# A change to a kernel

A Trainium2 kernel in raw Bass. Each change is traced through the code before it is run; then its result is given, and at the end why.

## The kernel

This version passes the check below. Parts that the changes do not touch are left out, as marked.

~~~python
from contextlib import ExitStack
import concourse.bass as bass
from concourse import mybir
F32, F16 = mybir.dt.float32, mybir.dt.float16
I32, U32, U16 = mybir.dt.int32, mybir.dt.uint32, mybir.dt.uint16
ALU = mybir.AluOpType
ACT = mybir.ActivationFunctionType
AX_X = mybir.AxisListType.X
N = 1250
TP = 125
NT = N // TP
D = 768
KD = D // 128
NREL = 3
EP = 125
NBUCKET = NREL * NT
EXPERTS = 8
HID = 384
KH = HID // 128
HEADS = 12
HD = 64
QC = 2 * TP
LAYERS = ((6, 896, "1"), (7, 768, "2"), (6, 768, "3"))
WMAX = 7 * 384
TYPE_ROWS = 35
NODE_COLS = ((0, 418), (418, 416), (834, 416))
BANKS3 = ((0, 512), (512, 512), (1024, 226))
PICKS = {"m0": 1, "m1": 2}
SLOT_TILES = {tag: (n * N + 127 * EXPERTS) // 128 for tag, n in PICKS.items()}
TABLE_COLS = {tag: n + 1 for tag, n in SLOT_TILES.items()}
PACKED_OVER = 4
SPREAD = ((0, 112), (112, TP))
PARTS = 16 * len(SPREAD)
HALF = N // 2
HALVES = 2 * NBUCKET
UNIT = 3
# ... lines 37 to 42 stand in the diff
    EJ = E // EP
    UNITS = E // (UNIT * 128) + HALVES + 1
    ETILES = UNIT * UNITS
    ctx = ExitStack()
    with ctx:
        sems = {}
        def sem(name):
            if name not in sems:
                sems[name] = ctx.enter_context(nc.semaphore(name))
            return sems[name]
        def sb(name, shape, dt=F32, scope=ctx):
            return scope.enter_context(nc.sbuf_tensor(name, shape, dt))
        ident = sb("ident", [128, 128])
        bias_b = sb("bias_b", [128, 896])
        inv_cnt = sb("inv_cnt", [128, NT, NREL])
        dinv = sb("dinv", [128, NT])
        stats = sb("stats", [128, NT, 2, 6])
        meanvar = sb("meanvar", [128, NT, 2])
        rstd = sb("rstd", [128, NT])
        scaled = sb("scaled", [128, NT])
        two_rstd = sb("two_rstd", [128, NT, 2])
        minus_half = sb("minus_half", [128, NT])
        gates = sb("gates", [128, NT, EXPERTS])
        token = sb("token", [128, NT])
        ident16 = sb("ident16", [128, 128], F16)
        one_of = sb("one_of", [128, 128], F16)
        before = sb("before", [128, 128], F16)
        ones_col = sb("ones_col", [128, 2], F16)
        eye8 = sb("eye8", [128, EXPERTS])
        emb_t = sb("emb_t", [128, TYPE_ROWS])
        top_val = sb("top_val", [128, NT, 8])
        top_idx = sb("top_idx", [128, NT, 8], U32)
        top_idx_f = sb("top_idx_f", [128, NT, 8])
        logit = sb("logit", [128, NT, EXPERTS])
        row_max = sb("row_max", [128, 2, NT], F16)
        soft = sb("soft", [128, NT, EXPERTS])
        share = sb("share", [128, 4, NT])
        recip = sb("recip", [128, 2])
        router32 = sb("router32", [128, KD, EXPERTS])
        router_hi = sb("router_hi", [128, KD, EXPERTS], F16)
        router_lo = sb("router_lo", [128, KD, EXPERTS], F16)
        pidx = sb("pidx", [128, 4])
        tstart_i = sb("tstart_i", [128, HALVES + 1], I32)
        wraw = sb("wraw", [128, WMAX])
        whi = sb("whi", [128, 2, WMAX], F16)
        wlo = sb("wlo", [128, 2, WMAX], F16)
        qk_bias = sb("qk_bias", [128, 12])
        b1_cols = sb("b1_cols", [128, EXPERTS * KH])
        mt = ExitStack()
        rows_ring = sb("rows_ring", [128, 3, 2 * D], F16, mt)
        out_ring = sb("out_ring", [128, 2, D], F32, mt)
        gt_hi = sb("gt_hi", [128, KD, 128], F16, mt)
        gt_lo = sb("gt_lo", [128, KD, 128], F16, mt)
        ht_hi = sb("ht_hi", [128, KH, 128], F16, mt)
        ht_lo = sb("ht_lo", [128, KH, 128], F16, mt)
        gelu32 = sb("gelu32", [128, KH, 128], F32, mt)
        chosen = sb("chosen", [128, 2, NT, EXPERTS], F32, mt)
        chosen16 = sb("chosen16", [128, NT, EXPERTS], F16, mt)
        expert_slot = sb("expert_slot", [128, NT, EXPERTS], F32, mt)
        picked_slot = sb("picked_slot", [128, NT, EXPERTS], F32, mt)
        token_slot = sb("token_slot", [128, 2, NT], F32, mt)
        token_slot_i = sb("token_slot_i", [128, 3, 2, NT], I32, mt)
        token_addr_f = sb("token_addr_f", [128, 2, NT], F32, mt)
        token_addr = sb("token_addr", [128, 2, NT], U32, mt)
        records = sb("records", [128, 2, NT, 4], F32, mt)
        expert_tiles_f = sb("expert_tiles_f", [128, EXPERTS], F32, mt)
        expert_tiles_i = sb("expert_tiles_i", [128, EXPERTS], I32, mt)
        expert_start = sb("expert_start", [128, EXPERTS + 1], F32, mt)
        expert_start_i = sb("expert_start_i", [128, EXPERTS + 1], I32, mt)
        expert_slot0 = sb("expert_slot0", [128, EXPERTS], F32, mt)
        table = sb("table", [128, TABLE_COLS["m1"], 4], F32, mt)
        gather_row = sb("gather_row", [128, TABLE_COLS["m1"]], U32, mt)
        scatter_row = sb("scatter_row", [128, TABLE_COLS["m1"]], U32, mt)
        slot_gate = sb("slot_gate", [128, TABLE_COLS["m1"]], F32, mt)
        mt.close()
        yb = ExitStack()
        second_back = sb("second_back", [128, NT, D], F32, yb)
        yb.close()
        hT_hi = sb("hT_hi", [128, 7, N], F16)
        hT_lo = sb("hT_lo", [128, 7, N], F16)
        hT_hi_flat, hT_lo_flat = (t[:, :, :].rearrange("p k n -> p (k n)") for t in (hT_hi, hT_lo))
        acc = sb("acc", [128, NT, 896])
# ... lines 125 to 134 stand in the diff
        y_lo = sb("y_lo", [128, NT, 448], F16, y)
        edge = ExitStack()
        pad_records = [sb(f"pad_records{i}", [128, cols, 4], F32, edge) for i, cols in enumerate(TABLE_COLS.values())]
        lane_f = sb("lane_f", [128, EJ], F32, edge)
        tile_f = sb("tile_f", [128, EJ], F32, edge)
        dst1 = sb("dst1", [128, EJ], F32, edge)
        src1 = sb("src1", [128, EJ], F32, edge)
        perm_tile = sb("perm_tile", [128, PERM_RING, ETILES + 1], F16, edge)
        perm_dst = sb("perm_dst", [128, PERM_RING, 128], F16, edge)
        perm_src = sb("perm_src", [128, PERM_RING, 128], F16, edge)
        early = ExitStack()
        early_rows = [[sb(f"early_{q}{r}", [128, NT, 448], F16, early) for q in ("hi", "lo")] for r in range(NREL - 1)]
        raw = ExitStack()
        type_raw = sb("type_raw", [128, NREL, 896], F32, raw)
        raw.close()
        early_rows.append([sb(f"early_{q}2", [128, NT, 448], F16, early) for q in ("hi", "lo")])
        early_hi, early_lo = ([e[q] for e in early_rows] for q in range(2))
        early.close()
        e_src = sb("e_src", [128, EJ], I32, edge)
        e_dst = sb("e_dst", [128, EJ], I32, edge)
        e_typ = sb("e_typ", [128, EJ], I32, edge)
        src_tile = sb("src_tile", [128, 2, EJ], I32, edge)
        src_loc = sb("src_loc", [128, EJ], F32, edge)
        kind = sb("kind", [128, EJ], F32, edge)
        second_half = sb("second_half", [128, EJ], F32, edge)
        bucket = sb("bucket", [128, EJ], F16, edge)
        mask = sb("mask", [128, HALVES, EJ], F16, edge)
        pick_col = sb("pick_col", [128, 184], F16, edge)
        pick_row = sb("pick_row", [128, 64], F16, edge)
        earlier = sb("earlier", [128, 128], F16, edge)
        cum = sb("cum", [128, EJ + 1], F32, edge)
        col_i = sb("col_i", [128, EJ], I32, edge)
        col16 = sb("col16", [128, EJ], F16, edge)
        tiles_i = sb("tiles_i", [128, 2], I32, edge)
        tiles_f = sb("tiles_f", [128, 1], F32, edge)
        tiles16 = sb("tiles16", [128, 2], F16, edge)
        first_slot = sb("first_slot", [128, 1], F32, edge)
        slot = sb("slot", [128, 2, EJ], F32, edge)
        slot_i = sb("slot_i", [128, EJ], I32, edge)
        lane_i = sb("lane_i", [128, EJ], I32, edge)
        tile_i = sb("tile_i", [128, EJ], I32, edge)
        root_raw = sb("root_raw", [128, 896], F32, edge)
        edge.close()
        adj_all = sb("adj", [128, NBUCKET * N + 4], F16, y)
        adj = adj_all[:, 0:NBUCKET * N].rearrange("p (b n) -> p b n", n=N)
        y.close()
        e0 = ExitStack()
        stage = sb("stage", [128, 2, D], F32, e0)
        again = sb("again", [128, 2, D], F32, e0)
        ln_w = sb("ln_w", [128, D], F32, e0)
        ln_b = sb("ln_b", [128, D], F32, e0)
        e1 = ExitStack()
        packed_rows = sb("packed_rows", [128, 3, 2, D], F16, e1)
        w2_raw = sb("w2_raw", [128, KH * D], F32, e1)
        w2_hi = sb("w2_hi", [128, 2, KH * D], F16, e1)
        w2_lo = sb("w2_lo", [128, 2, KH * D], F16, e1)
        gate_t = sb("gate_t", [EXPERTS, N], F32, e1)
        b2_rows = sb("b2_rows", [EXPERTS, D], F32, e1)
        e1.close()
        e2 = ExitStack()
        first_back = sb("first_back", [128, NT, D], F32, e2)
        gcn_stage = sb("gcn_stage", [128, 2, D], F32, e2)
        e2.close()
        e0.close()
        gc = ExitStack()
        rows_hi = sb("rows_hi", [128, NT, D], F16, gc)
        rows_lo = sb("rows_lo", [128, NT, D], F16, gc)
        v0_hi = sb("v0_hi", [128, KD * 384], F16, gc)
        v0_lo = sb("v0_lo", [128, KD * 384], F16, gc)
        n1_stage = sb("n1_stage", [128, 2, D], F32, gc)
        gc.close()
        n1 = ExitStack()
        sb("below_n1", [128, 59072], mybir.dt.uint8, n1)
        n1_w = sb("n1_w", [128, D], F32, n1)
        n1_b = sb("n1_b", [128, D], F32, n1)
        n1.close()
        at = ExitStack()
        v_parts = sb("v_parts", [128, NT, HEADS, 129], F16, at)
        q_a = sb("q_a", [128, 2, N], F16, at)
        k_a = sb("k_a", [128, 2, N], F16, at)
        q_b = sb("q_b", [128, 2, N], F16, at)
        k_b = sb("k_b", [128, 2, N], F16, at)
        p32 = sb("p32", [128, 4, 2 * QC], F32, at)
        p_hi = sb("p_hi", [128, 2, NT, QC + 6], F16, at)
        p_lo = sb("p_lo", [128, 2, NT, QC + 6], F16, at)
        o_pair = sb("o_pair", [128, NT, 128], F32, at)
        ot_hi = sb("ot_hi", [128, N], F16, at)
        ot_lo = sb("ot_lo", [128, N], F16, at)
        at.close()
        ps = ctx.enter_context(nc.psum_tensor("ps", [128, 8, 512], F32))
        x3_dram = nc.dram_tensor("x3_dram", [N, D], F32, kind="Internal").ap()
        early_dram = nc.dram_tensor("early_products", [2 * NREL, 2, TP, NT * 448], F16, kind="Internal").ap()
        rows_dram = nc.dram_tensor("token_rows", [N, 2 * D], F16, kind="Internal").ap()
        table_dram, moe_dram = {}, {}
        for tag, cols_ in TABLE_COLS.items():
            table_dram[tag] = nc.dram_tensor(f"table_{tag}", [128 * cols_, 4], F32, kind="Internal").ap()
            moe_dram[tag] = nc.dram_tensor(f"moe_{tag}", [N + 128 * cols_, D], F32, kind="Internal").ap()
        pieces = []
        def piece(src, k, cols, done, value):
            pieces.append((src, k, cols, done, value))
            return len(pieces) - 1
        steps = []
        for L, (K, O, nm) in enumerate(LAYERS):
            Oc = O // 2
            order = [(c, r) for c in range(2) for r in (None, 0, 1, 2)]
            if L == 0:
                order.sort(key=lambda s: s[1] is not None)
            for n, (c, r) in enumerate(order):
                w = a[f"root{nm}"] if r is None else a[f"rel{nm}"][r]
                v = w[0:128 * K, :].rearrange("(k p) n -> p k n", p=128)[:, :, c * Oc:(c + 1) * Oc]
                steps.append((L, c, r, piece(v, K, Oc, "y_full", NT * (8 * L + n + 1))))
        gcn_pieces = [piece(a["gcn_w"].rearrange("(k p) n -> p k n", p=128)[:, :, c * 384:(c + 1) * 384],
# ... lines 247 to 262 left out
        def row(reg3, i, lo, hi, parts=TP):
            return reg3[:parts, bass.ds(i, 1), lo:hi].rearrange("p o n -> p (o n)")
        def cols(t2, start, n, parts=128):
            return t2[:parts, bass.ds(start, n)]
# ... lines 267 to 269 left out
        def all_rows(v, c0=0, c1=None):
            v = v.rearrange("(o d) -> o d", o=1)
            return lambda lo, hi: v[:, c0:c1].broadcast_to([hi - lo, v[:, c0:c1].shape[1]])
# ... lines 273 to 373 left out
        def _(pool):
            pool.iota(pidx[:, 0:1], [[0, 1]], base=0, channel_multiplier=1,
                      allow_small_or_imprecise_dtypes=True).then_inc(sem("iota_ready"), 1)
            pool.iota(iota_n[:, :], [[1, N]], base=0, channel_multiplier=0,
# ... lines 378 to 429 left out
            def move_rows(tag):
                pool.wait_ge(sem("padded"), 32)
                pool.wait_ge(sem("records"), nth(tag))
                for c in range(PICKS[tag]):
                    for m in range(NT):
                        pool.indirect_dma_start(table_dram[tag][:, :],
                                                bass.IndirectOffsetOnAxis(ap=token_addr[:TP, c, m:m + 1], axis=0),
# ... lines 437 to 440 left out
                pool.nop().then_inc(sem(f"{tag}_out_free"), 2)
                def gather(t):
# ... lines 443 to 446 left out
                    pool.indirect_dma_start(rows_ring[:, t % 3, :], None, rows_dram[:, :],
                                            bass.IndirectOffsetOnAxis(ap=gather_row[:, t:t + 1], axis=0)
# ... lines 449 to 451 left out
                for t in range(SLOT_TILES[tag]):
                    if t + 2 < TABLE_COLS[tag]:
                        gather(t + 2)
                    if t:
                        pool.wait_ge(sem(f"{tag}_scattered"), 16 * t)
                        pool.nop().then_inc(sem(f"{tag}_out_free"), 1)
                    pool.wait_ge(sem(f"{tag}_o_left"), t + 2)
                    pool.wait_ge(sem(f"{tag}_o_right"), t + 2)
                    rows_of_tile = bass.IndirectOffsetOnAxis(ap=scatter_row[:, t:t + 1], axis=0)
# ... lines 461 to 486 left out
        def _(act):
# ... lines 488 to 519 left out
            def relational(L, when="late"):
                K, O, nm = LAYERS[L]
                Oc = O // 2
                for n, c, r, g, product, aggregation, stored in parts_of(L, when):
# ... lines 524 to 542 left out
                    if product:
# ... lines 544 to 548 left out
                        if stored:
                            if n + 1 == FIRST_LATE:
                                for q in range(2):
                                    act.wait_ge(sem(f"early_out{q}"), 2 * EARLY_STORES)
                                act.nop().then_inc(sem("adj_free"), 4)
# ... lines 554 to 581 left out
            def adjacency(first, last):
                with act.Fori(first, last) as bq:
                    for q in range(4):
                        act.wait_ge(sem("adj_full"), 4 * bq + q + 1)
                        act.activation(row(adj, 2 * bq + q // 2, HALF * (q % 2), HALF * (q % 2 + 1)),
                                       ps[:TP, 2 * q:2 * q + 2, :].rearrange("p a b -> p (a b)")[:, :HALF],
# ... lines 588 to 614 left out
            def experts(tag):
# ... lines 616 to 620 left out
                def tile(x, t, nxt=lambda *parts: None):
# ... lines 622 to 636 left out
                    act.activation(row(out_ring, t % 2, 0, 384, 128), ps[:, 4, 0:384], ACT.Copy,
                                   scale=slot_gate[:, bass.ds(t, 1)]).then_inc(sem(f"{tag}_o_left"), 1)
# ... lines 639 to 651 left out
                act.nop().then_inc(sem(f"{tag}_o_left"), SLOT_TILES[tag])
# ... lines 653 to 670 left out
            for k in range(KD):
                act.wait_ge(sem("z_full"), 18 * NT + k + 1)
                for q, (c0, w) in enumerate(NODE_COLS):
                    ins = act.activation(hT_hi[:, k, c0:c0 + w], ps[:, 3 * (k % 2) + q, 0:w], ACT.Copy)
# ... lines 675 to 684 left out
            for c in range(2):
                with act.Fori(0, NT // 2) as i:
                    for u in range(2):
                        m = 2 * i + u
                        act.wait_ge(sem("v_biased"), NT * c + m + 1)
                        act.activation(v_parts[:TP, bass.ds(m, 1), 6 * c:6 * c + 6, 0:HD].rearrange("p o h d -> p (o h) d"),
# ... lines 691 to 694 left out
            act.nop().then_inc(sem("exp_done"), 5)
            def queries_keys(j, jobs):
                for n in jobs:
                    which, c = QK_JOBS[n]
                    c0, w = NODE_COLS[c]
# ... lines 700 to 705 left out
                    for hh in range(2):
                        P0 = slice(64 * hh, 64 * hh + 64)
                        p, b = ps[P0, (job - 1) % 2, 0:w], qk_bias[P0, 6 * which + j:6 * which + j + 1]
                        act.activation((q_a, k_a)[which][0:64, hh, c0:c0 + w], p, ACT.Identity, bias=b)
                        act.activation(p32[0:64, 2 * (job % 2) + hh, 0:w], p, ACT.Identity, bias=b).then_inc(sem("qk_moved"), 1)
            queries_keys(0, range(6))
            for j in range(HEADS // 2):
# ... lines 713 to 734 left out
                for t, (c0, w) in enumerate(((0, 500), (500, 500), (1000, 250))):
# ... lines 736 to 738 left out
                    act.activation(ot_hi[:, c0:c0 + w], ps[:, 5 + t, 0:w], ACT.Copy).then_inc(sem("ot_high"), 1)
# ... lines 740 to 759 left out
        def _(dve):
# ... lines 761 to 774 left out
            then(dve.tensor_scalar(ident[:, :], iota_n[:, :128], pidx[:, 0:1], None, ALU.is_equal))
            dve.memset(one_of[:, :], 1.0)
            dve.tensor_scalar(ident16[:, :], iota_n[:, :128], pidx[:, 0:1], None, ALU.is_equal)
            dve.tensor_scalar(pick_col[:, :], iota_n[:, :184], 60.0, None, ALU.is_equal)
            then(dve.tensor_scalar(before[:, :], iota_n[:, :128], pidx[:, 0:1], None, ALU.is_gt))
            dve.scalar_tensor_tensor(pick_col[:, :], iota_n[:, :184], 124.0, pick_col[:, :], ALU.is_equal, ALU.add)
# ... lines 781 to 784 left out
            dve.tensor_scalar(second_half[:EP, :], e_dst[:EP, :], float(HALF), None, ALU.is_ge)
# ... lines 786 to 789 left out
            for b in range(HALVES):
                dve.tensor_scalar(mask[:EP, b, :], bucket[:EP, :], float(b), None, ALU.is_equal).then_inc(sem("masks"), 1)
# ... lines 792 to 798 left out
            then(dve.tensor_scalar(tiles_f[:124, :], tiles_i[:124, 1:2], float(UNIT - 1), 683.0, ALU.add, ALU.mult))
# ... lines 800 to 803 left out
            then(dve.tensor_scalar(first_slot[:124, :], ps[:124, 3, 0:1], 128.0 * UNIT, None, ALU.mult))
# ... lines 805 to 815 left out
            def slots_of_edges():
# ... lines 817 to 822 left out
                dve.nop().then_inc(sem("slots_ready"), 1)
            def permute(j, k):
                dve.wait_ge(sem("perm_free"), j + 1)
                lane = cols(lane_f, j, 1, EP)
                dve.tensor_scalar(perm_tile[:EP, k, 0:ETILES], iota_n[:EP, :ETILES], cols(tile_f, j, 1, EP), None, ALU.is_equal)
                dve.tensor_scalar(perm_dst[:EP, k, :], iota_n[:EP, :128], lane, cols(dst1, j, 1, EP), ALU.is_equal, ALU.mult)
                dve.tensor_scalar(perm_src[:EP, k, :], iota_n[:EP, :128], lane, cols(src1, j, 1, EP), ALU.is_equal, ALU.mult
# ... lines 830 to 888 left out
            dve.tensor_scalar(onehot_rows, type_rows.rearrange("p (n m) -> p m n", m=NT), pidx[0:TYPE_ROWS, 1:2], None,
                              ALU.is_equal).then_inc(sem("types_ready"), 1)
# ... lines 891 to 910 left out
            def relational(L, when="late"):
# ... lines 912 to 914 left out
                for n, c, r, g, product, aggregation, stored in parts_of(L, when):
                    c0, c1 = c * Oc, (c + 1) * Oc
                    y_hi_, y_lo_ = (early_hi[r], early_lo[r]) if stored else (y_hi, y_lo)
                    def left(m):
                        if r is None:
                            dve.wait_ge(sem("y_full"), NT * (8 * L + n) + m + 1)
                            dve.tensor_tensor(row(acc, m, c0, c1), ps[:TP, m % 2, 0:Oc], bias_b[:TP, c0:c1], ALU.add
                                              ).then_inc(sem("y_free"), 1)
                        else:
                            dve.wait_ge(sem("y_high"), NT * (6 * L + 3 * c + r) + m + 1)
                            dve.tensor_tensor(row(y_lo_, m, 0, Oc), ps[:TP, m % 2, 0:Oc], row(y_hi_, m, 0, Oc), ALU.subtract
                                              ).then_inc(sem("y_free"), 1)
                    if when == "early":
                        for m in range(NT):
                            if n:
                                for j in early_columns(n, m):
                                    permute(j, j % PERM_RING)
                            left(m)
                            if 2 <= m < 2 + KD and n + 1 < FIRST_LATE:
                                weights_low(n + 1, m - 2)
                            if n == 1 and m >= 4:
                                types_low(m - 2)
                            if n == 0:
                                for b in range(6 * m, 6 * m + 6):
                                    select(b)
                        if n == 0:
                            slots_of_edges()
                    elif L and n == 0:
                        for m in range(NT + 1):
                            if m < NT:
                                low_parts(f"t{L}", m, K, True)
                            if m:
                                left(m - 1)
                    elif product:
                        with dve.Fori(0, NT // 2) as i:
                            for u in range(2):
                                m = 2 * i + u
                                if r is None:
                                    dve.wait_ge(sem("y_full"), NT * (8 * L + n) + m + 1)
                                    dve.tensor_tensor(row(acc, m, c0, c1), ps[:TP, u, 0:Oc], bias_b[:TP, c0:c1], ALU.add
                                                      ).then_inc(sem("y_free"), 1)
                                else:
                                    dve.wait_ge(sem("y_high"), NT * (6 * L + 3 * c + r) + m + 1)
                                    dve.tensor_tensor(row(y_lo_, m, 0, Oc), ps[:TP, u, 0:Oc], row(y_hi_, m, 0, Oc), ALU.subtract
                                                      ).then_inc(sem("y_free"), 1)
                    if aggregation:
                        z = 3 * c + r
                        dve.wait_ge(sem("y_free"), 2 + NT * (8 * L + n + 1))
                        dve.wait_ge(sem("z_free"), 2 + NT * (6 * L + z))
                        with dve.Fori(0, NT // 2) as i:
                            for u in range(2):
                                m = 2 * i + u
                                dve.wait_ge(sem("z_full"), NT * (6 * L + z) + m + 1)
                                dve.scalar_tensor_tensor(row(acc, m, c0, c1), ps[:TP, 2 + u, 0:Oc],
                                                         row(inv_cnt, m, r, r + 1), row(acc, m, c0, c1),
                                                         ALU.mult, ALU.add).then_inc(sem("z_free"), 1)
                if when == "late":
                    dve.wait_ge(sem("z_free"), 2 + 6 * NT * (L + 1))
            dve.nop().then_inc(sem("y_free"), 2)
            dve.nop().then_inc(sem("z_free"), 2)
            relational(0, "early")
            dve.wait_ge(sem("perm_free"), PERM_RING + EJ)
            for q in range(2):
                ins = dve.tensor_scalar(sorted_f[:, q, :], ps[:, 2 + q, 0:ETILES], -1.0, None, ALU.add)
# ... lines 979 to 987 stand in the diff
                for q in range(GROUP):
                    hi = dve.value_load(tstart_i[0:1, bass.ds(GROUP * bg + q + 1, 1)], min_val=1, max_val=UNITS)
                    with dve.Fori(lo, hi) as t:
                        for u in range(UNIT):
                            onehots(t, u, HALF * (q % 2))
                    lo = hi
            dve.wait_ge(sem("adj_full"), HALVES)
            dve.memset(adj_all[:, NBUCKET * N:], 0.0)
            then(dve.memset(ones_col[:, :], 1.0))
            dve.nop().then_inc(sem("ones_ready"), 1)
            dve.wait_ge(sem("counts"), 1)
            cnt = ps[:TP, 7, 0:NBUCKET].rearrange("p (m r) -> p m r", r=NREL)
            then(dve.tensor_scalar(inv_cnt[:TP, :, :], cnt, 1.0, None, ALU.max))
            then(dve.reciprocal(inv_cnt[:TP, :, :], inv_cnt[:TP, :, :]))
            then(dve.scalar_tensor_tensor(inv_cnt[:TP, :, :], cnt, 1.0, inv_cnt[:TP, :, :], ALU.min, ALU.mult))
            then(dve.tensor_reduce(dinv[:TP, :], cnt, AX_X, ALU.add))
            dve.tensor_scalar(dinv[:TP, :], dinv[:TP, :], 1.0, None, ALU.add).then_inc(sem("variance"), 1)
            relational(0)
            for L in (1, 2):
                relational(L)
            for m in range(NT):
                dve.wait_ge(sem(f"res_in{m // 5}"), PARTS)
                dve.scalar_tensor_tensor(acc[:TP, m, 0:D], acc[:TP, m, 0:D], 0.0, second_back[:TP, m, :], ALU.max, ALU.add
                                         ).then_inc(sem("res_sum"), 1)
            dve.wait_ge(sem("res_sum"), NT)
            def logits_in(tag):
                dve.wait_ge(sem("logits"), NT * nth(tag))
                then(dve.tensor_copy(logit[:TP, :, :], ps[:TP, 3, 0:NT * EXPERTS].rearrange("p (m e) -> p m e", e=EXPERTS)))
                for m in range(NT):
                    ins = dve.max(top_val[:TP, m, :], logit[:TP, m, :])
                then(ins)
                for m in range(NT):
                    ins = dve.max_index(top_idx[:TP, m, :], top_val[:TP, m, :], logit[:TP, m, :])
                then(ins)
                then(dve.tensor_copy(top_idx_f[:TP, :, :], top_idx[:TP, :, :]))
            def router_parts(tag, name, value):
                dve.wait_ge(sem(name), value)
                then(dve.tensor_copy(router_hi[:, :, :], router32[:, :, :]))
                dve.tensor_tensor(router_lo[:, :, :], router32[:, :, :], router_hi[:, :, :], ALU.subtract
                                  ).then_inc(sem("router"), 1)
            def slots(tag):
                picks = PICKS[tag]
                for c in range(picks):
                    for m in range(NT):
                        ins = dve.tensor_scalar(chosen[:TP, c, m, :], eye8[:TP, :], top_idx_f[:TP, m, c:c + 1], None,
                                                ALU.is_equal)
                then(ins)
                if picks == 1:
                    signal(dve.tensor_copy(chosen16[:TP, :, :], chosen[:TP, 0, :, :]), "chosen", nth(tag))
                else:
                    signal(dve.tensor_tensor(chosen16[:TP, :, :], chosen[:TP, 0, :, :], chosen[:TP, 1, :, :], ALU.add),
                           "chosen", nth(tag))
                dve.wait_ge(sem("ranked"), nth(tag))
                then(dve.tensor_scalar(expert_tiles_f[:, :], ps[:, 3, 0:EXPERTS], 127.0, None, ALU.add))
                then(dve.tensor_copy(expert_tiles_i[:, :], expert_tiles_f[:, :]))
                then(dve.tensor_scalar(expert_tiles_i[:, :], expert_tiles_i[:, :], 7, None, ALU.arith_shift_right))
                dve.tensor_scalar(expert_tiles_f[:, :], expert_tiles_i[:, :], 1.0, None, ALU.max)
                then(dve.memset(expert_start[:, 0:1], 0.0))
                for x in range(EXPERTS):
                    then(dve.tensor_tensor(expert_start[:, x + 1:x + 2], expert_start[:, x:x + 1],
                                           expert_tiles_f[:, x:x + 1], ALU.add))
                dve.tensor_copy(expert_start_i[:, :], expert_start[:, :])
                then(dve.tensor_scalar(expert_slot0[:, :], expert_start[:, 0:EXPERTS], 128.0, None, ALU.mult))
                for m in range(NT):
# ... lines 1052 to 1071 left out
                dve.nop().then_inc(sem("records"), 1)
# ... lines 1073 to 1085 left out
            def experts(tag):
# ... lines 1087 to 1091 left out
                dve.nop().then_inc(sem(f"{tag}_table"), 1)
                dve.nop().then_inc(sem(f"{tag}_o_left"), 1)
                dve.nop().then_inc(sem(f"{tag}_o_right"), 1)
                tokens_low(tag, 0)
                def tile(t, nxt=lambda *parts: None):
# ... lines 1097 to 1111 left out
                    dve.tensor_scalar(row(out_ring, t % 2, 384, D, 128), ps[:, 5, 0:384], slot_gate[:, bass.ds(t, 1)],
# ... lines 1113 to 1126 left out
                dve.nop().then_inc(sem(f"{tag}_o_right"), SLOT_TILES[tag])
# ... lines 1128 to 1175 left out
            for k in range(KD):
                dve.wait_ge(sem("sums_high"), k + 1)
                for q, (c0, w) in enumerate(NODE_COLS):
                    ins = dve.tensor_tensor(hT_lo[:, k, c0:c0 + w], ps[:, 3 * (k % 2) + q, 0:w], hT_hi[:, k, c0:c0 + w],
# ... lines 1180 to 1204 left out
            for m in range(NT + 2):
                if m < NT:
                    gcn_row(m)
                if m == NT - 1:
                    dve.nop().then_inc(sem("v_low"), 2)
# ... lines 1210 to 1214 left out
            for c in range(2):
                with dve.Fori(0, NT // 2) as i:
                    for u in range(2):
# ... lines 1218 to 1224 left out
                        vp = lambda lo, hi: v_parts[:TP, bass.ds(m, 1), 6 * c:6 * c + 6, lo:hi].rearrange("p o h d -> p (o h) d")
                        dve.tensor_tensor(vp(HD + 1, 129), v32.rearrange("p (h d) -> p h d", d=HD), vp(0, HD), ALU.subtract
                                          ).then_inc(sem("v_low"), 1)
                if c == 0:
# ... lines 1229 to 1235 left out
                    dve.nop().then_inc(sem("p_low"), 2)
                    dve.nop().then_inc(sem("o_free"), 2)
                    dve.nop().then_inc(sem("pr_free"), 4)
                    dve.nop().then_inc(sem("max_free"), 2)
# ... lines 1240 to 1244 left out
            def queries_keys(j, n):
                which, c = QK_JOBS[n]
                c0, w = NODE_COLS[c]
                dve.wait_ge(sem("qk_moved"), 2 * (6 * j + n + 1))
                hi = (q_a, k_a)[which]
                lo = q_b[0:64, :, c0:c0 + w] if which == 0 else k_a[64:128, :, c0:c0 + w]
                dup = q_a[64:128, :, c0:c0 + w] if which == 0 else k_b[0:64, :, c0:c0 + w]
                dve.tensor_copy(dup, hi[0:64, :, c0:c0 + w])
                at = 2 * ((6 * j + n + 1) % 2)
                dve.tensor_tensor(lo, p32[0:64, at:at + 2, 0:w], hi[0:64, :, c0:c0 + w], ALU.subtract
# ... lines 1255 to 1282 left out
            for j in range(HEADS // 2):
# ... lines 1284 to 1316 left out
                for t, (c0, w) in enumerate(((0, 500), (500, 500), (1000, 250))):
                    dve.wait_ge(sem("ot_high"), 3 * j + t + 1)
                    dve.tensor_tensor(ot_lo[:, c0:c0 + w], ps[:, 5 + t, 0:w], ot_hi[:, c0:c0 + w], ALU.subtract
# ... lines 1320 to 1338 left out
            for m in range(NT):
                dve.tensor_scalar(gates[:TP, m, :], eye8[:TP, :], top_idx_f[:TP, m, 0:1], share[:TP, 2, m:m + 1],
                                  ALU.is_equal, ALU.mult)
                ins = dve.tensor_scalar(soft[:TP, m, :], eye8[:TP, :], top_idx_f[:TP, m, 1:2], share[:TP, 3, m:m + 1],
                                        ALU.is_equal, ALU.mult)
# ... lines 1344 to 1359 left out
        def _(pe):
# ... lines 1361 to 1443 left out
                K, O, nm = LAYERS[L]
                def product(m):
                    w = weights(g)
                    pe.wait_ge(sem("y_free"), NT * 8 * L + m + 1)
                    node_rows(K, m, w, ps[:TP, m % 2, 0:O // 2]).then_inc(sem("y_full"), 1)
                def ready(m):
                    pe.wait_ge(sem("z_free"), 2 + 6 * NT * L - NT + m + 1)
                transposed(f"t{L}", K, from_acc, ready, product=product)
            def relational(L, when="late"):
                K, O, nm = LAYERS[L]
                Oc = O // 2
                for n, c, r, g, product, aggregation, stored in parts_of(L, when):
                    if L and n == 0:
                        first_product(L, g)
                        continue
                    if product:
                        w = weights(g)
                    if when == "early":
                        for m in range(NT):
                            pe.wait_ge(sem("y_free"), NT * n + m + 1)
                            if n == 0:
                                pe.wait_ge(sem("types_ready"), 3)
                            node_rows(K, m, w, ps[:TP, m % 2, 0:Oc], n).then_inc(sem("y_full"), 1)
                            if n == 1 and 3 <= m < 9:
                                types(m - 1)
                            if n == 0:
                                for b in range(6 * m, 6 * m + 6):
                                    rank(b)
                            else:
                                for j in early_columns(n, m):
                                    permute(j, j % PERM_RING)
                        continue
                    with pe.Fori(0, NT // 2) if product else ExitStack() as i:
                        for u in range(2 if product else 0):
                            m = 2 * i + u
                            pe.wait_ge(sem("y_free"), NT * (8 * L + n) + m + 1)
                            node_rows(K, m, w, ps[:TP, u, 0:Oc]).then_inc(sem("y_full"), 1)
                    if not aggregation:
                        continue
                    z = 3 * c + r
                    ys_hi, ys_lo = y_hi, y_lo
                    if stored:
                        ys_hi, ys_lo = early_back_rows(z)
                        pe.wait_ge(sem(f"early_back{z % 2}"), EARLY_STORES * (z // 2 + 1))
                    else:
                        pe.wait_ge(sem("y_free"), NT * (8 * L + n + 1))
                    with pe.Fori(0, NT // 2) as i:
                        for u in range(2):
                            m = 2 * i + u
                            pe.wait_ge(sem("z_free"), NT * (6 * L + z) + m + 1)
                            for s in range(NT):
                                if not stored and s >= NT - 2:
                                    pe.wait_ge(sem("y_free"), 2 + NT * (8 * L + n) + s + 1)
                                x = cols(adj[:, NT * r + s, :], m * TP, TP, TP)
                                pe.matmul(ps[:TP, 2 + u, 0:Oc], x, ys_hi[:TP, s, 0:Oc], start=(s == 0), stop=False)
                                ins = pe.matmul(ps[:TP, 2 + u, 0:Oc], x, ys_lo[:TP, s, 0:Oc], start=False, stop=(s == NT - 1))
                            ins.then_inc(sem("z_full"), 1)
            def from_acc(m, k):
                return acc[:TP, m, 128 * k:128 * (k + 1)]
            def normalized(m):
                pe.wait_ge(sem("h0_ready"), m + 1)
            pe.nop().then_inc(sem("perm_free"), PERM_RING)
            for n in range(2):
                types(n)
# ... lines 1508 to 1514 stand in the diff
                for b in range(GROUP):
                    q = b % 4
                    hi = pe.value_load(tstart_i[0:1, bass.ds(GROUP * bg + b + 1, 1)], min_val=1, max_val=UNITS)
                    pe.wait_ge(sem("adj_free"), GROUP * bg + b + 1)
                    for c, (c0, w) in enumerate(BANKS2):
                        pe.matmul(ps[:TP, 2 * q + c, :w], zeros[:, :TP], zeros[:, :w], start=True, stop=False,
                                  skip_group_check=True)
                    with pe.Fori(lo, hi) as t:
# ... lines 1523 to 1529 stand in the diff
                        ins = pe.matmul(ps[:TP, 2 * q + c, 0:1], zeros[:, :TP], zeros[:, 0:1], start=False, stop=True,
                                        skip_group_check=True)
                    ins.then_inc(sem("adj_full"), 1)
                    lo = hi
            pe.wait_ge(sem("adj_free"), 4 + HALVES)
            pe.wait_ge(sem("ones_ready"), 1)
            for m in range(NT):
                for r in range(NREL):
                    for s in range(NT):
                        c0 = (NT * r + s) * N + m * TP
                        ins = pe.matmul(ps[:, 7, m * NREL + r:m * NREL + r + 1], adj_all[:TP, c0:c0 + 128],
                                        ones_col[:TP, 0:1], start=(s == 0), stop=(s == NT - 1))
            ins.then_inc(sem("counts"), 1)
            relational(0)
            for L in (1, 2):
                relational(L)
            def staged(tag, router=None):
                def ready(m):
                    pe.wait_ge(sem("staged"), staged_before(tag) + m + 1)
                if router:
                    pe.wait_ge(sem("router"), nth(router))
                transposed(tag, KD, lambda m, k: stage[:TP, m % 2, 128 * k:128 * (k + 1)], ready, router)
            def ranks(tag):
                pe.wait_ge(sem("chosen"), nth(tag))
                flat = chosen16[:TP, :, :].rearrange("p m e -> p (m e)")
                pe.matmul(ps[:TP, 2, 0:NT * EXPERTS], before[:TP, 0:TP], flat, start=True, stop=False)
                for d in range(1, NT):
                    pe.matmul(ps[:TP, 2, d * EXPERTS:NT * EXPERTS], one_of[:TP, 0:TP], flat[:, 0:(NT - d) * EXPERTS],
                              start=False, stop=(d == NT - 1))
                for m in range(NT):
                    ins = pe.matmul(ps[:, 3, 0:EXPERTS], one_of[:TP, :], chosen16[:TP, m, :], start=(m == 0), stop=(m == NT - 1))
                ins.then_inc(sem("ranked"), 1)
            def turn_tokens(tag, t):
                pe.wait_ge(sem(f"{tag}_gathered"), 16 * (t + 1))
                for k in range(2 * KD):
                    lhs = row(rows_ring, t % 3, 128 * k, 128 * (k + 1), 128)
                    q = k % KD
                    ins = pe.matmul(ps[:, 2 * (k // KD) + q // 4, (q % 4) * 128:(q % 4 + 1) * 128], lhs, ident16[:, :], start=True, stop=True)
                ins.then_inc(sem(f"{tag}_turned"), 1)
            def experts(tag):
                turn_tokens(tag, 0)
                for x in range(EXPERTS):
                    w1h, w1l = (w[:, x % 2, 0:KD * HID].rearrange("p (k n) -> p k n", k=KD) for w in (whi, wlo))
                    w2h, w2l = (w[:, x % 2, :].rearrange("p (k n) -> p k n", k=KH) for w in (w2_hi, w2_lo))
                    lo = pe.value_load(expert_start_i[0:1, x:x + 1], min_val=0, max_val=SLOT_TILES[tag])
                    hi = pe.value_load(expert_start_i[0:1, x + 1:x + 2], min_val=1, max_val=SLOT_TILES[tag])
                    pe.wait_ge(sem("w1_split"), 3 * (block_of(tag) + x + 1))
                    pe.wait_ge(sem("w2_split"), 3 * (block_of(tag) + x + 1))
                    with pe.Fori(lo, hi) as t:
                        pe.wait_ge(sem(f"{tag}_tokens_high"), t + 1)
                        pe.wait_ge(sem(f"{tag}_tokens_low"), t + 1)
                        for hc in range(KH):
                            f = slice(128 * hc, 128 * hc + 128)
                            if hc == 2:
                                pe.wait_ge(sem(f"{tag}_h_low"), KH * t + 1)
                            for k in range(KD):
                                p = ps[:, 6 + hc % 2, 0:128]
                                pe.matmul(p, w1h[:, k, f], gt_hi[:, k, :], start=(k == 0), stop=False)
                                pe.matmul(p, w1h[:, k, f], gt_lo[:, k, :], start=False, stop=False)
                                ins = pe.matmul(p, w1l[:, k, f], gt_hi[:, k, :], start=False, stop=(k == KD - 1))
                            ins.then_inc(sem(f"{tag}_h_full"), 1)
                        turn_tokens(tag, t + 1)
                        pe.wait_ge(sem(f"{tag}_h_low"), KH * (t + 1))
                        pe.wait_ge(sem(f"{tag}_o_left"), t + 1)
# ... lines 1594 to 1602 left out
                pe.nop().then_inc(sem(f"{tag}_turned"), TABLE_COLS[tag])
# ... lines 1604 to 1607 left out
            def source_sums(k, s):
                pe.wait_ge(sem("y_free"), 2 + 24 * NT + s + 1)
                for x in (rows_hi, rows_lo):
                    for q, (c0, w) in enumerate(NODE_COLS):
                        ins = pe.matmul(ps[:, 3 * (k % 2) + q, 0:w], x[:TP, s, 128 * k:128 * (k + 1)],
                                        adj[:TP, 2 * NT + s, c0:c0 + w], start=(s == 0 and x is rows_hi),
# ... lines 1614 to 1659 left out
            pe.nop().then_inc(sem("pv_full"), 4)
            pe.wait_ge(sem("v_low"), 2 + 2 * NT)
            def queries_keys(j, n):
                wh, wl = weights(qk_pieces[j])
                which, c = QK_JOBS[n]
                c0, w = NODE_COLS[c]
# ... lines 1666 to 1672 left out
                for k in range(KD):
                    pe.matmul(p, wh[:, k, f], hT_hi[:, k, c0:c0 + w], start=(k == 0), stop=False)
                    pe.matmul(p, wh[:, k, f], hT_lo[:, k, c0:c0 + w], start=False, stop=False)
                    ins = pe.matmul(p, wl[:, k, f], hT_hi[:, k, c0:c0 + w], start=False, stop=(k == KD - 1))
                ins.then_inc(sem("qk_full"), 1)
            def maxima(j, tiles):
                for i in tiles:
# ... lines 1680 to 1682 left out
                    for c, (c0, w) in enumerate(BANKS3):
                        ins = pe.matmul(ps[:TP, max_bank(i) + c, :w], q_a[:, h2, t * TP:(t + 1) * TP],
                                        k_a[:, h2, c0:c0 + w], start=True, stop=True)
# ... lines 1686 to 1705 left out
            for j in range(HEADS // 2):
# ... lines 1707 to 1714 left out
                def scores(qc, h2):
                    n = 10 * j + 2 * qc + h2
                    for kp in range(5):
                        pe.wait_ge(sem("exp_done"), 5 * n + kp + 1)
                        for e in range(2):
                            kt = 2 * kp + e
                            p = ps[:TP, kp, QC * e:QC * (e + 1)]
                            pe.matmul(p, k_a[:, h2, kt * TP:(kt + 1) * TP], q_a[:, h2, bass.ds(qc * QC, QC)],
                                      start=True, stop=False)
                            ins = pe.matmul(p, k_b[0:96, h2, kt * TP:(kt + 1) * TP], q_b[0:96, h2, bass.ds(qc * QC, QC)],
# ... lines 1725 to 1814 left out
~~~

## The check

Each version is built for the chip and then run in the instruction-level simulator with its race detector on. The run must end, and the outputs must be finite and agree with the reference within bounds. A version can fail by a data race, a semaphore race, a deadlock, NaN or inf, wrong values, a read of memory that it has not written, or a refusal by the build. The simulator fills memory that was never written with NaN and refuses most reads of bytes that still belong to an earlier tile.

## Change 1, to the kernel above

~~~diff
--- before.py
+++ after.py
@@ -37,6 +37,7 @@
 PERM = 5
 PERM_RING = 7
 GROUP = 20
+SETS = 2
 BANKS2 = ((0, 512), (512, HALF - 512))
 def build(nc, a, out):
     E = a["src"].shape[0]
@@ -125,10 +126,10 @@
         onehot = ExitStack()
         iota_n = sb("iota_n", [128, N], F16, onehot)
         sorted_f = sb("sorted_f", [128, 2, ETILES], F32, onehot)
-        oh_dst = sb("oh_dst", [128, UNIT, HALF + 1], F16, onehot)
-        oh_src = sb("oh_src", [128, UNIT, TP + 1], F16, onehot)
         zeros = sb("zeros", [128, 512], F16, onehot)
         type_rel = sb("type_rel", [64, 2 * NREL, 448], F16, onehot)
+        oh_dst = sb("oh_dst", [128, SETS * UNIT, HALF + 1], F16, onehot)
+        oh_src = sb("oh_src", [128, SETS * UNIT, TP + 1], F16, onehot)
         onehot.close()
         y = ExitStack()
         y_hi = sb("y_hi", [128, NT, 448], F16, y)
@@ -979,9 +980,10 @@
             then(ins)
             def onehots(t, u, c0):
                 e = UNIT * t + u
+                k = bass.ds(t % SETS * UNIT + u, 1)
                 dve.wait_ge(sem("onehot_free"), e + 1)
-                dve.tensor_scalar(oh_src[:, u, 0:TP], iota_n[:, :TP], sorted_f[:, 1, bass.ds(e, 1)], None, ALU.is_equal)
-                dve.tensor_scalar(oh_dst[:, u, 0:HALF], iota_n[:, c0:c0 + HALF], sorted_f[:, 0, bass.ds(e, 1)],
+                dve.tensor_scalar(oh_src[:, k, 0:TP], iota_n[:, :TP], sorted_f[:, 1, bass.ds(e, 1)], None, ALU.is_equal)
+                dve.tensor_scalar(oh_dst[:, k, 0:HALF], iota_n[:, c0:c0 + HALF], sorted_f[:, 0, bass.ds(e, 1)],
                                   None, ALU.is_equal).then_inc(sem("onehot_ready"), 1)
             with dve.Fori(0, HALVES // GROUP) as bg:
                 lo = dve.value_load(tstart_i[0:1, bass.ds(GROUP * bg, 1)], min_val=0, max_val=UNITS - 1)
@@ -1508,7 +1510,7 @@
             transposed("t0", KD, from_acc, normalized)
             relational(0, "early")
             pe.wait_ge(sem("y_free"), 2 + 8 * NT)
-            pe.nop().then_inc(sem("onehot_free"), UNIT)
+            pe.nop().then_inc(sem("onehot_free"), SETS * UNIT)
             pe.wait_ge(sem("starts_ready"), 1)
             with pe.Fori(0, HALVES // GROUP) as bg:
                 lo = pe.value_load(tstart_i[0:1, bass.ds(GROUP * bg, 1)], min_val=0, max_val=UNITS - 1)
@@ -1523,7 +1525,8 @@
                         for v in range(UNIT):
                             pe.wait_ge(sem("onehot_ready"), UNIT * t + v + 1)
                             for c, (c0, w) in enumerate(BANKS2):
-                                ins = pe.matmul(ps[:TP, 2 * q + c, :w], oh_src[:, v, 0:TP], oh_dst[:, v, c0:c0 + w],
+                                k = bass.ds(t % SETS * UNIT + v, 1)
+                                ins = pe.matmul(ps[:TP, 2 * q + c, :w], oh_src[:, k, 0:TP], oh_dst[:, k, c0:c0 + w],
                                                 start=False, stop=False, skip_group_check=True)
                             ins.then_inc(sem("onehot_free"), 1)
                     for c in range(2):
~~~

### Trace

1. The diff, in order.
- Hunk 1 adds `SETS = 2`.
- Hunk 2 moves `zeros` and `type_rel` ahead of `oh_dst` and `oh_src` in scope `onehot`, and grows both one-hot buffers from 3 to 6 slots.
- Hunk 3 (DVE) picks slot `k = bass.ds(t % SETS * UNIT + u, 1)` for the two writes under `onehot_free`/`onehot_ready`.
- Hunk 4 (PE) seeds `onehot_free` with 6 instead of 3.
- Hunk 5 (PE) reads the same slot expression for both matmul operands, with outputs in banks `2 * q + c`.

2. Slot indices. For t=0 the slots are 0,1,2; for t=1 they are 3,4,5; for t=2 they are 0,1,2 again. For odd t the expression is 3+u, at most 5, which is inside 6. DVE and PE use the same formula on the same t, because both take `lo` and `hi` from `tstart_i` at the same indices. The pairing holds.

3. Does the larger seed let DVE overwrite a slot still being read? DVE waits `onehot_free >= e + 1`. With seed 6, e=0..5 pass at once. For e=6 (t=2, slot 0) the wait is 7, met only by PE's first increment, attached to the last matmul on e=0. The Trainium skill, "TensorE: Matmul & The Clock Gate", states that matmuls complete in program order, so both matmuls of e=0 are done. For e=7 the wait is 8, after e=1. A middle trip, e=100 (t=33, u=1, slot 4), waits for 101, which is 95 frees, so e=94 (t=31, u=1, slot 4) is done. The last unit keeps the same distance of 6. The ring protocol is sound provided t advances without gaps, as `lo = hi` gives inside a group.

4. Readiness. `onehot_ready` is incremented by the `oh_dst` write, following `oh_src` on the strict FIFO VectorE. PE waits `UNIT * t + v + 1`, which equals e+1. That count is independent of the slot count and needs no new value.

5. Operand form. `oh_src[:, k, 0:TP]` now keeps a middle dimension of size 1, so the write is [128,1,125] against an input of [128,125]; the same holds for matmul operands. Other printed uses pass through `row`, which merges that dimension. Dimension 0 still supplies the partitions, and later dimensions step inside the row, which is what the hardware takes. Whether the builder compares shapes strictly is not shown, so a refusal remains possible but unsupported.

6. Space in scope `onehot`, bytes per partition, from a base X:
- `iota_n`: 1250·2 = 2500.
- `sorted_f`: 2·ETILES·4 = 8·ETILES.
- `zeros`: 1024.
- `type_rel`: 6·448·2 = 5376.
- `oh_dst`: 6·626·2 = 7512 (was 3756).
- `oh_src`: 6·126·2 = 1512 (was 756).

The old total is 13412 + 8·ETILES. The new total is 17924 + 8·ETILES. E is not printed, but `UNITS` is at least 61, so ETILES is at least 183 and `sorted_f` at least 1464 bytes. The new total is at least 19388.

7. What shares those addresses? `onehot.close()` comes before `y = ExitStack()`, so `y_hi` begins again at X: 10·448·2 = 8960 bytes, then `y_lo` another 8960, ending at X+17920. After that the `edge` tensors start, and after `edge.close()`, `adj_all` starts at the same X+17920. The old one-hot region stayed below this border as long as 8·ETILES was at most 4508, so ETILES up to 563; the PSUM reads `ps[:, 2 + q, 0:ETILES]` in one bank keep it at 512 or less. The new region crosses the border by 4 + 8·ETILES bytes, at least 1468. Any padding of the small tensors would only increase that.

8. Do the `edge` tensors at the border suffer? `pad_records`, `lane_f`, `tile_f` and the permutation operands lie there. `permute` reads `lane_f` and `tile_f` before the one-hots, and DVE waits `perm_free >= PERM_RING + EJ` first. The moved `type_rel` and `zeros` end at X + 8900 + 8·ETILES, at most 12996, well below `edge`. That covers the visible permutation users; the readers of `pad_records` are in left-out lines.

9. Does `adj` suffer? ACT's `adjacency` does `act.wait_ge(sem("adj_full"), 4 * bq + q + 1)` and then writes `row(adj, 2 * bq + q // 2, HALF * (q % 2), ...)`. For bq=0, q=0 this is adj row 0, elements 0..624: bytes X+17920 to X+19170. For q=1 it is X+19170 to X+20420. `oh_src` starts at X+16412+8·ETILES. At the smallest ETILES, 183, that is X+17876, so the first ACT write covers most of slots 0 to 5 of `oh_src`. At ETILES=339 (E=20000, say), `oh_src` starts at X+19124 and `oh_dst` slot 5 spans X+17872 to X+19124, so the first write hits nearly all of `oh_dst` slot 5 and part of `oh_src` slot 0. The overlap exists for any E.

10. Does some wait order the first ACT write after the last one-hot use? `adj_full` reaches 1 when PE has closed half-bucket 0; 59 half-buckets remain. DVE's next writes wait only on `onehot_free`, which PE increments. PE waits `adj_free >= GROUP * bg + b + 1`, and the `nop` gives 4 at the start, so b=1,2,3 proceed with no ACT copy finished. ACT's copy of half-bucket 0 therefore runs beside DVE writing, and PE reading, the one-hots of half-buckets 1 to 3. Nothing orders these accesses to the same SBUF bytes.

11. From b=4 on, `adj_free >= 5` orders PE after ACT's first copy, but DVE then rewrites the slots over the finished adj row 0. Its contents would be one-hot values when `counts` and the aggregation read them. Wrong values would follow too, but only later.

12. Weighing. The six-slot ring closes by the seed of 6 and the matching modulo. The enlarged region does not: it extends past X+17920 into `adj`, which ACT fills while the one-hots are live. The unordered overlap appears at the first adjacency copies on every schedule, before the wrong sums reach an output. A shape refusal is a smaller possibility. The forecast is a data race between ACT's `adj` write and the DVE/PE accesses to `oh_src`/`oh_dst`.

Verdict before the run: it fails with a data race (chance of passing: 4 in 100).

### Result

The version read memory that it had not written, or went out of bounds.

~~~text
RuntimeError: Attempt to read data for sbuf tensor oh_src (id: 76) accessed memory that's potentially conflicting with
  - adj (line 55, 
~~~

## Trying a fix

Step 9 of the trace found this fault: the read of `oh_src` named in the message meets bytes that `adj` claims, since hunk 2 pushes the one-hots past the end of `y_lo`. The message is cut inside its list, after line 55. The repair needs six slots below that border.

~~~diff
--- before.py
+++ after.py
@@ -128,5 +128,7 @@
         sorted_f = sb("sorted_f", [128, 2, ETILES], F32, onehot)
         zeros = sb("zeros", [128, 512], F16, onehot)
-        type_rel = sb("type_rel", [64, 2 * NREL, 448], F16, onehot)
+        before_onehots = ExitStack()
+        type_rel = sb("type_rel", [64, 2 * NREL, 448], F16, before_onehots)
+        before_onehots.close()
         oh_dst = sb("oh_dst", [128, SETS * UNIT, HALF + 1], F16, onehot)
         oh_src = sb("oh_src", [128, SETS * UNIT, TP + 1], F16, onehot)
~~~

Sharing the bytes of `type_rel` brings the total to 12548 + 8·ETILES, at most 16644 with ETILES up to 512, below 17920. PE waits for `y_free` at 2 + 8·NT before seeding `onehot_free`, so all eight early products are done before the one-hots are written. The risk is a left-out later reader of `type_rel`, or a left-out early writer of bytes that the one-hots now reach; neither seems likely. Chance of passing: 85 in 100.

The patched version passed the check.

The run confirms the layout and both rings in the simulator; the patched version was not run on a chip. The patch cures the fault and keeps all six slots in both buffers, giving up only the separate bytes of `type_rel`. The accesses to `type_rel` stand in left-out lines, so that it is dead by then rests on the passing run, not on printed code. "The repair needs six slots below that border" is too strict: bytes clear of every live tensor would do. The run tested no hunk alone, and no other printed place needs mending.

## Why change 1 failed

The section on the check gives the rule: most reads of bytes that still belong to an earlier tile are refused. The message names such a read, of `oh_src` on bytes of `adj`. Before the change the scope ended at 13412 + 8·ETILES bytes, at most 17508, because `ps[:, 2 + q, 0:ETILES]` fits one bank, so `adj` was out of reach. A chip would be harmed too: `adj_free` starts at 4, so no printed wait holds ACT's copy back from later one-hots, and the Trainium skill's overview page says that engines synchronize only through semaphores.

The trace in hindsight. Steps 6 to 11 recount correctly and reach the cause. Step 12 went wrong: it ended in "a data race between ACT's `adj` write and the DVE/PE accesses" and took for granted that the race would be reported first. Step 9 puts two named tensors on the same bytes, so the ownership check could stop the run at PE's read. The trace never tested its overlap against that rule. The missing order in step 10 is real in the code, but no run shows the race detector reporting it.

Step 11 named a second fault: one-hots written over finished `adj` rows. The patched version does not have it, since both one-hot buffers end below `adj`. Step 5's doubt about the size-1 middle dimension is settled for the build and the simulator by the patched version, which keeps those operands. Step 5 also said that the other printed uses pass through `row`, which is not so: the `v_parts` accesses index with `bass.ds(m, 1)` and merge the dimension by their own `rearrange`. That slip does not bear on the result.

To carry over. When a ring buffer grows inside a closed scope whose addresses are reused, add up its new end against the start of each later tensor still live beside it. If they overlap, test the simulator's ownership check on reads as well as the race detector before naming the first failure.
